# A change to a kernel

A Trainium2 kernel in raw Bass. Each change is traced through the code before it is run; then its result is given, and at the end why.

## The inputs

From the reference program:

~~~python
kernel_name = 'mk_adj_ffn_d1_adj_r2_c61a5a'
~~~

The reference program's inputs, by name, type and shape:

~~~text
x: float32 [8, 1024, 128]
adj: int32 [8, 1024, 1024]
L0_gnn_W: float32 [128, 128]
L0_gnn_a: float32 [1, 256]
L0_ffn_Wr: float32 [128, 8]
L0_ffn_br: float32 [8]
L0_ffn_W1: float32 [8, 128, 128]
L0_ffn_b1: float32 [8, 128]
L0_ffn_g1: float32 [8, 128]
L0_ffn_be1: float32 [8, 128]
L0_ffn_m1: float32 [8, 128]
L0_ffn_v1: float32 [8, 128]
L0_ffn_W2: float32 [8, 128, 128]
L0_ffn_b2: float32 [8, 128]
L0_ffn_g2: float32 [8, 128]
L0_ffn_be2: float32 [8, 128]
L0_ffn_m2: float32 [8, 128]
L0_ffn_v2: float32 [8, 128]
L0_ffn_Wo: float32 [8, 128, 128]
L0_ffn_bo: float32 [8, 128]
~~~

## The kernel

This version passes the check below. Parts that the changes do not touch are left out, as marked.

~~~python
from contextlib import ExitStack
import concourse.bass as bass
from concourse import mybir
P = 128
F32 = mybir.dt.float32
F32R = mybir.dt.float32r
BF16 = mybir.dt.bfloat16
I32 = mybir.dt.int32
ALU = mybir.AluOpType
ACT = mybir.ActivationFunctionType
AX_X = mybir.AxisListType.X
LN_EPS = 1e-5
BN_EPS = 1e-3
SLOPE = 0.2
MASKED = 1e30
LAG = 3
def gat_moe(nc, x, adj, gnn_W, gnn_a, Wr, br, W1, b1, g1, be1, m1, v1, W2, b2, g2, be2, m2, v2, Wo, bo, out):
    B, N, D = x.shape
    E, _, H = W1.shape
    U = N // P
    NT = N // P
    assert B == 8 and U == 8 and E == 8 and D == P and H == P
    TOK = B * P
    HALF = TOK // 2
# ... lines 25 to 27 left out
    with ctx:
        def sb(name, shape, dt=F32):
            return ctx.enter_context(nc.sbuf_tensor(name, shape, dt))
        def sem(name):
            return ctx.enter_context(nc.semaphore(name))
        ident = sb("ident", [P, P])
# ... lines 34 to 38 left out
        h_all = sb("h_all", [P, B, NT, D])
# ... lines 40 to 48 left out
        x1 = sb("x1", [P, 3 * TOK])
# ... lines 50 to 57 left out
        xn_y = sb("xn_y", [P, TOK])
        xT_hi = sb("xT_hi", [P, TOK], F32R)
        xT_lo = sb("xT_lo", [P, TOK], F32R)
        a1 = sb("a1", [P, TOK])
        a1_hi = sb("a1_hi", [P, 2, TOK], F32R)
        a1_lo = sb("a1_lo", [P, 2, TOK], F32R)
        a2 = sb("a2", [P, 2, TOK])
        route_b = sb("route_b", [P, E, P])
        W1_hi = sb("W1_hi", [P, E * H], F32R)
        W1_lo = sb("W1_lo", [P, E * H], F32R)
        W2_hi = sb("W2_hi", [P, E * H], F32R)
        W2_lo = sb("W2_lo", [P, E * H], F32R)
        Wo_sb = sb("Wo_sb", [P, E, D])
        Wr_sb = sb("Wr_sb", [P, E])
        node_sum = sb("node_sum", [P, TOK // 2])
        meanT = sb("meanT", [P, P])
# ... lines 74 to 76 left out
        bn_s = sb("bn_s", [P, 2 * E])
        bn_t = sb("bn_t", [P, 2 * E])
        neg_t2 = sb("neg_t2", [P, E])
        t2_diag = sb("t2_diag", [P, E * E])
        bo_sb = sb("bo_sb", [E, D])
        y_const = sb("y_const", [E, D])
# ... lines 83 to 92 left out
        route = sb("route", [P, E])
        routeT = sb("routeT", [E, P])
        yc_T = sb("yc_T", [P, P])
        pro_x = a2
        pro_xn = xn_y
        pro_xnT = a1
        s2_b = x1[:, TOK:2 * TOK]
        W1_raw = x1[:, 2 * TOK:3 * TOK]
        W2_raw = route_b[:].rearrange("p e h -> p (e h)")
        bank = ctx.enter_context(nc.psum_tensor("bank", [P, 8, 512], F32))
        za = bank[:, 0:2, :].rearrange("p a n -> p (a n)")
        zb = bank[:, 2:4, :].rearrange("p a n -> p (a n)")
        yb = bank[:, 4:6, :].rearrange("p a n -> p (a n)")
        ptb = bank[:, 6, :]
        ob = bank[:, 7, :]
# ... lines 108 to 114 left out
        w_loaded = sem("w_loaded")
# ... lines 116 to 125 left out
        bn_step = sem("bn_step")
        s2_psum = sem("s2_psum")
        s2_ready = sem("s2_ready")
        W1_hi_ready = sem("W1_hi_ready")
        W2_scaled = sem("W2_scaled")
        W2_hi_ready = sem("W2_hi_ready")
        lows_ready = sem("lows_ready")
        yc_psum = sem("yc_psum")
        yc_ready = sem("yc_ready")
        pst = sem("pst")
# ... lines 136 to 140 left out
        pTc = sem("pTc")
        ph = sem("ph")
        phc = sem("phc")
        pl = sem("pl")
        pr = sem("pr")
        prc = sem("prc")
# ... lines 147 to 155 left out
        x1_ready = sem("x1_ready")
# ... lines 157 to 160 left out
        xn_ready = sem("xn_ready")
# ... lines 162 to 165 left out
        meanT_psum = sem("meanT_psum")
# ... lines 167 to 173 left out
        route_ready = sem("route_ready")
        rb_psum = sem("rb_psum")
        rb_ready = sem("rb_ready")
# ... lines 177 to 184 left out
        a1_ready = sem("a1_ready")
        hi1_ready = sem("hi1_ready")
        lo1_ready = sem("lo1_ready")
        z2_ready = sem("z2_ready")
        a2_ready = sem("a2_ready")
        z3_done = sem("z3_done")
        def runs(first, last, v):
            return not isinstance(v, int) or first <= v <= last
        def turn(u, s, lag):
            return (u - 1, s - lag) if s >= lag else (u - 2, s - lag + E)
        def await_turns(eng, semaphore, value):
            if not isinstance(value, int) or value > 0:
                eng.wait_ge(semaphore, value)
        def over_groups(eng, body, last):
            body(1)
            with eng.Fori(2, U) as u:
                body(u)
            for u in range(U, last + 1):
                body(u)
        block = ctx.enter_context(nc.Block())
        @block.sync
        def _(sp):
            def load_tile(u, s, wait):
                n = 8 * u + s
                if wait:
                    sp.wait_ge(mask_ready, n - 1)
                sp.dma_start(adj_t[:, s % 2, :], adj[s, bass.ds(u * P, P), :]).then_inc(adj_loaded[s % 2], 16)
                if not isinstance(n, int) or n >= 4:
                    sp.wait_ge(x1_ready, n - 3)
                sp.dma_start(x_t[:, s % 4, :], x[s, bass.ds(u * P, P), :]).then_inc(xt_loaded[s % 4], 16)
            def load_batch(b):
                if b >= 2:
                    sp.wait_ge(pxn, b - 1)
                sp.dma_start(pro_x[:, b % 2, :].rearrange("p (t d) -> p t d", d=D), x_tiles[b]).then_inc(
                    prox_loaded[b % 2], 16)
            load_batch(0)
            sp.sem_inc(stored, 16)
            sp.dma_start(W_sb[:], gnn_W).then_inc(gnn_loaded, 16)
            sp.dma_start(a_cols[:], gnn_a.rearrange("o (c p) -> p (o c)", c=2), allow_slow_non_contiguous=True).then_inc(gnn_loaded, 16)
            load_batch(1)
            for s in range(2):
                load_tile(0, s, False)
            sp.wait_ge(rows_clear, 1)
            for i, v in enumerate((v1, v2, g1, g2, b1, b2, m1, m2, be1, be2)):
                sp.dma_start(prm_rows[i * E:(i + 1) * E, :], v).then_inc(prm_loaded, 16)
            sp.dma_start(W1_raw.rearrange("p (e h) -> p e h", e=E), W1.rearrange("e d h -> d e h")).then_inc(w_loaded, 16)
            sp.dma_start(route_b[:], W2.rearrange("e d h -> d e h")).then_inc(w_loaded, 16)
            sp.dma_start(Wo_sb[:], Wo.rearrange("e h d -> h e d")).then_inc(w_loaded, 16)
            sp.dma_start(Wr_sb[:], Wr).then_inc(w_loaded, 16)
            sp.dma_start(br_b[:], br.partition_broadcast(P)).then_inc(w_loaded, 16)
            sp.dma_start(bo_sb[:], bo).then_inc(w_loaded, 16)
            for b in range(2, B):
                load_batch(b)
                load_tile(0, b, True)
            def store(g):
                sp.wait_ge(out_ready, g + 1)
                slot = x1[:, bass.ds((g % 3) * TOK, TOK)].rearrange("p (b d) -> p b d", b=B)
                sp.dma_start(out_groups[g] if isinstance(g, int) else
                             out_groups[bass.ds(g, 1)].rearrange("t p b d -> (t p) b d"), slot).then_inc(stored, 16)
            for s in range(8):
                load_tile(1, s, True)
            with sp.Fori(2, U) as u:
                for s in range(8):
                    load_tile(u, s, True)
                store(u - 2)
            store(U - 2)
            store(U - 1)
            sp.wait_ge(stored, 16 * (U + 1))
        @block.gpsimd
        def _(pool):
# ... lines 255 to 263 left out
            def score_table(b):
                pool.wait_ge(prc, b + 1)
                nc.gpsimd.tensor_scalar(neg_r02[:, b], neg_r[:, b], SLOPE, 1.0, ALU.mult, ALU.mult).then_inc(pr02, 1)
            def batch_rstd(b):
                pool.wait_ge(pve, b + 1)
                if b >= 1:
                    pool.wait_ge(pxn, b)
                tt(pro_rstd[:], pro_var[:], minus_half[:, 0:NT], ALU.pow).then_inc(prs, 1)
# ... lines 272 to 284 left out
            tt(bn_t[:], bn_t[:], bn_s[:], ALU.mult).then_inc(bn_step, 1)
            pool.wait_ge(bn_step, 5)
            tt(bn_t[:], bn_t[:], pair[4], ALU.add).then_inc(bn_step, 1)
            pool.wait_ge(bn_step, 6)
            nc.gpsimd.tensor_scalar(neg_t2[:], bn_t[:, E:2 * E], -1.0, None, ALU.mult).then_inc(bn_step, 1)
            nc.gpsimd.tensor_copy(t2_diag[:, 0:E * E:E + 1], bn_t[:, E:2 * E]).then_inc(bn_step, 1)
            for b in range(3, B):
                batch_rstd(b)
                score_table(b - 1)
            score_table(B - 1)
            pool.wait_ge(w_loaded, 16 * 6)
            pool.wait_ge(W1_hi_ready, 1)
            tt(W1_lo[:], W1_raw, W1_hi[:].bitcast(F32), ALU.subtract).then_inc(lows_ready, 1)
            pool.wait_ge(s2_ready, 1)
            tt(W2_raw, W2_raw, s2_b, ALU.mult).then_inc(W2_scaled, 1)
            pool.wait_ge(W2_hi_ready, 1)
            tt(W2_lo[:], W2_raw, W2_hi[:].bitcast(F32), ALU.subtract).then_inc(lows_ready, 1)
            def group_rstd(g):
                pool.wait_ge(var_ready, g + 1)
                if not isinstance(g, int):
                    pool.wait_ge(xn_ready, g)
                nc.gpsimd.tensor_tensor(rstd[:], var_eps[:], minus_half[:, 0:B], ALU.pow).then_inc(rstd_ready, 1)
            def group_sum(g):
                pool.wait_ge(xn_ready, g + 1)
                if not isinstance(g, int):
                    pool.wait_ge(meanT_psum, g)
                tt(node_sum[:], xn_y[:, 0:TOK // 2], xn_y[:, TOK // 2:TOK], ALU.add).then_inc(sum_step, 1)
                pool.wait_ge(sum_step, 3 * g + 1)
                tt(node_sum[:, 0:TOK // 4], node_sum[:, 0:TOK // 4], node_sum[:, TOK // 4:TOK // 2], ALU.add).then_inc(sum_step, 1)
                pool.wait_ge(sum_step, 3 * g + 2)
                tt(node_sum[:, 0:P], node_sum[:, 0:P], node_sum[:, P:2 * P], ALU.add).then_inc(sum_step, 1)
            group_rstd(0)
            group_sum(0)
            with pool.Fori(1, U) as g:
                group_rstd(g)
                group_sum(g)
        @block.scalar
        def _(act):
            def relu1(u, s):
                g, e = turn(u, s, LAG)
                if not runs(0, U - 1, g):
                    return
                k = E * g + e
                act.wait_ge(z1_ready, k + 1)
                await_turns(act, lo1_ready, k)
                nc.scalar.activation(a1[:], za, ACT.Relu, bias=bn_t[:, e:e + 1], scale=bn_s[:, e:e + 1]).then_inc(a1_ready, 1)
            def hi1(u, s):
                g, e = turn(u, s, LAG)
                if not runs(0, U - 1, g):
                    return
                k = E * g + e
                act.wait_ge(a1_ready, k + 1)
                await_turns(act, z2_ready, k - 1)
                nc.scalar.activation(a1_hi[:, e % 2], a1[:], ACT.Copy).then_inc(hi1_ready, 1)
            def copy_pT(u, s, half):
                b = (s - 1) % 8
                m = 8 * u + s - 1
                if not runs(0, 8 * U - 1, m):
                    return
                act.wait_ge(pt_psum, 2 * m + half + 1)
                if half == 0:
                    await_turns(act, o_ready, m)
                nc.scalar.activation(probsT[:, 4 * half:4 * half + 4].rearrange("p t i -> p (t i)"), ptb, ACT.Copy).then_inc(pt_copied, 1)
            def add_edges(u, s):
                if not runs(0, U - 1, u):
                    return
                n = 8 * u + s
                act.wait_ge(adj_loaded[s % 2], 16 * (4 * u + s // 2 + 1))
                await_turns(act, score_ready, n)
                nc.scalar.activation(mask[:], adj_t[:, s % 2, :], ACT.Relu, bias=big[:, 0:1], scale=-MASKED).then_inc(mask_ready, 1)
            def exponentials(u, s):
                if not runs(0, U - 1, u):
                    return
                n = 8 * u + s
                act.wait_ge(score_ready, n + 1)
                await_turns(act, pt_psum, 2 * n)
                nc.scalar.activation(probs[:], score[:], ACT.Exp, bias=row_min[:, s % 2:s % 2 + 1], scale=-1.0,
                                     accum_out=row_sum[:, s % 2:s % 2 + 1]).then_inc(p_ready, 1)
            def step(u, s):
                    n = 8 * u + s
                    g = u - 1
                    relu1(u, s)
                    copy_pT(u, s, 0)
                    if s == LAG and runs(0, U - 1, g):
                        act.wait_ge(meanT_psum, g + 1)
                        nc.scalar.activation(meanT[:], ob[:, 0:P], ACT.Copy).then_inc(meanT_ready, 1)
                    add_edges(u, s)
                    copy_pT(u, s, 1)
                    hi1(u, s)
                    if s == LAG - 1 and runs(0, U - 1, g):
                        act.wait_ge(xT_psum, g + 1)
                        nc.scalar.activation(xT_hi[:], za, ACT.Copy).then_inc(xhi_ready, 1)
                    if s == LAG + 1 and runs(0, U - 1, g):
                        act.wait_ge(rb_psum, g + 1)
                        await_turns(act, a2_ready, 8 * g)
                        nc.scalar.activation(route_b[:].rearrange("p e f -> p (e f)"), za, ACT.Copy).then_inc(rb_ready, 1)
                    exponentials(u, s)
                    if s == LAG and runs(0, U - 1, g):
                        act.wait_ge(loff_ready, g + 1)
                        nc.scalar.activation(route_e[:], logit_off[:], ACT.Exp, accum_out=route_sum[:]).then_inc(re_ready, 1)
            for b in range(B + 1):
                if b < B:
                    act.wait_ge(pT, b + 1)
                    if b >= 1:
                        act.wait_ge(ph, b)
                    nc.scalar.activation(pro_xnT[:], za, ACT.Copy).then_inc(pTc, 1)
                if b >= 1:
                    copy_pT(0, b - 1, 0)
                    if b == 1:
                        act.wait_ge(consts, 4)
                    add_edges(0, b - 1)
                if b < B:
                    act.wait_ge(pr, b + 1)
                    nc.scalar.activation(neg_r[:, b], pro_r, ACT.Copy, scale=-1.0).then_inc(prc, 1)
                if b >= 1:
                    copy_pT(0, b - 1, 1)
                if b < B:
                    act.wait_ge(ph, b + 1)
                    nc.scalar.activation(h_all[:, b], pro_h[:, :, 0:D], ACT.Copy).then_inc(phc, 1)
                if b >= 1:
                    exponentials(0, b - 1)
                if b == 1:
                    act.wait_ge(prm_psum, 1)
                    nc.scalar.activation(prm[:], bank[:, 6, 0:10 * E], ACT.Copy).then_inc(prm_ready, 1)
                if b == 4:
                    act.wait_ge(w_loaded, 16 * 6)
                    nc.scalar.activation(W1_hi[:], W1_raw, ACT.Copy).then_inc(W1_hi_ready, 1)
            act.wait_ge(s2_psum, 1)
            nc.scalar.activation(s2_b, za, ACT.Copy).then_inc(s2_ready, 1)
            act.wait_ge(yc_psum, 1)
            nc.scalar.activation(y_const[:], bank[0:E, 2, 0:D], ACT.Copy).then_inc(yc_ready, 1)
            def iteration(u):
                for s in range(8):
                    if u is not None and not (isinstance(u, int) and u > U and s > 5):
                        step(u, s)
                    if isinstance(u, int) and u == 1 and s == 0:
                        act.wait_ge(W2_scaled, 1)
                        nc.scalar.activation(W2_hi[:], W2_raw, ACT.Copy).then_inc(W2_hi_ready, 1)
            over_groups(act, iteration, U + 1)
        @block.vector
        def _(dve):
# ... lines 426 to 432 left out
            def batch(b):
                return pro_x[:, b % 2, :].rearrange("p (t d) -> p t d", d=D)
# ... lines 435 to 447 left out
            def batch_normalise(b):
                dve.wait_ge(prs, b + 1)
                if b >= 1:
                    dve.wait_ge(pT, b)
                for t in range(NT):
                    last = v.tensor_scalar(xn3[:, t, :], batch(b)[:, t, :], pro_mv[:, t, 0:1], pro_rstd[:, t:t + 1],
                                           ALU.subtract, ALU.mult)
                last.then_inc(pxn, 1)
            def batch_scores(b):
                dve.wait_ge(phc, b + 1)
                v.tensor_scalar(neg_l08[:, b * U:(b + 1) * U], pro_h[:, :, D], -(1.0 - SLOPE), None, ALU.mult).then_inc(pl, 1)
            def x1_tile(um, b):
                return x1[:, bass.ds((um % 3) * TOK + b * D, D)]
            def step(u, s):
                    g = u - 1
                    n = 8 * u + s
                    live = runs(0, U - 1, u)
# ... lines 465 to 512 left out
                    if s == 1 and runs(0, U - 1, g):
                        dve.wait_ge(mv_ready, 8 * g + 8)
                        v.tensor_scalar(var_eps[:], mean_var[:, :, 1], LN_EPS, None, ALU.add).then_inc(var_ready, 1)
                    ge, e = turn(u, s, LAG)
                    if runs(0, U - 1, ge):
                        k = E * ge + e
                        dve.wait_ge(hi1_ready, k + 1)
                        v.tensor_tensor(a1_lo[:, e % 2], a1[:], a1_hi[:, e % 2].bitcast(F32), ALU.subtract).then_inc(lo1_ready, 1)
                    if s == LAG - 1 and runs(0, U - 1, g):
                        dve.wait_ge(xhi_ready, g + 1)
                        v.tensor_tensor(xT_lo[:], za, xT_hi[:].bitcast(F32), ALU.subtract).then_inc(xlo_ready, 1)
                    if s == LAG and runs(0, U - 1, g):
                        dve.wait_ge(lg_psum, g + 1)
                        await_turns(dve, loff_ready, g)
                        v.scalar_tensor_tensor(logits[:], za[:, 0:E], 1.0 / B, br_b[:], ALU.mult, ALU.add).then_inc(lg_ready, 1)
                    if s == LAG and runs(0, U - 1, g):
                        dve.wait_ge(lg_ready, g + 1)
# ... lines 530 to 532 left out
                    if s == LAG + 2 and runs(0, U - 1, u - 2):
                        dve.wait_ge(yT_psum, u - 1)
                        slot = x1[:, bass.ds(((u - 2) % 3) * TOK, TOK)]
                        v.tensor_tensor(slot, slot, za, ALU.add).then_inc(out_ready, 1)
                    if s == LAG + 3 and runs(0, U - 1, g):
                        dve.wait_ge(rT_psum, g + 1)
                        v.tensor_copy(routeT[:], za[0:E, 0:P]).then_inc(rT_ready, 1)
                    if s == LAG + 4 and runs(0, U - 1, g):
                        dve.wait_ge(yc2_psum, g + 1)
                        await_turns(dve, y_ready, g)
                        v.tensor_copy(yc_T[:], za[:, 0:P]).then_inc(yc2_ready, 1)
                    ge, e = turn(u, s, LAG + 1)
                    if runs(0, U - 1, ge):
                        k = E * ge + e
                        dve.wait_ge(z2_ready, k + 1)
                        await_turns(dve, z3_done, k - 1)
                        if e == 0:
                            dve.wait_ge(rb_ready, ge + 1)
                        v.scalar_tensor_tensor(a2[:, e % 2].rearrange("p (b f) -> p b f", b=B),
                                               zb.rearrange("p (b f) -> p b f", b=B), neg_t2[:, e:e + 1],
                                               route_b[:, e:e + 1, :].to_broadcast([P, B, P]),
                                               ALU.max, ALU.mult).then_inc(a2_ready, 1)
                    if s == LAG + 1 and runs(0, U - 1, u - 2):
                        dve.wait_ge(z3_done, 8 * (u - 1))
                        dve.wait_ge(yc2_ready, u - 1)
                        v.tensor_tensor(xn_y[:].rearrange("p (b f) -> p b f", b=B), yb.rearrange("p (b f) -> p b f", b=B),
                                        yc_T[:].unsqueeze(1).to_broadcast([P, B, P]), ALU.add).then_inc(y_ready, 1)
            batch_stats(0)
            for b in range(B + 1):
# ... lines 562 to 571 left out
            def iteration(u):
                for s in range(8):
                    if not (isinstance(u, int) and u > U and s > 5):
                        step(u, s)
            over_groups(dve, iteration, U + 1)
        @block.tensor
        def _(pe):
            mm = nc.tensor.matmul
            pe.wait_ge(ident_ready, 1)
            pe.wait_ge(gnn_loaded, 32)
            nc.tensor.transpose(bank[:, 6, 0:D], W_sb[:], ident[:]).then_inc(WT_psum, 1)
            mm(bank[:, 0, 0:2], W_sb[:], a_cols[:], start=True, stop=True)
            mm(bank[:, 1, 0:P], W_sb[:], a_cols[:, 1:2].to_broadcast([P, P]), start=True, stop=True).then_inc(wl_psum, 1)
            def three(z, w_hi, w_lo, a_hi, a_lo):
                for w, a, first, final in ((w_hi, a_hi, True, False), (w_hi, a_lo, False, False), (w_lo, a_hi, False, True)):
                    for i in range(2):
                        last = mm(z[:, i * HALF:(i + 1) * HALF], w, a[:, i * HALF:(i + 1) * HALF], start=first, stop=final)
                return last
            def transpose_group(src, done):
                for b in range(B):
                    last = nc.tensor.transpose(za[:, b * P:(b + 1) * P], src[:, b * P:(b + 1) * P], ident[:])
                last.then_inc(done, 1)
            def layer1(u, s):
# ... lines 595 to 599 left out
                    pe.wait_ge(xlo_ready, g + 1)
                if s == LAG + 1 and runs(0, U - 1, u - 1):
                    pe.wait_ge(lg_ready, u)
                if s == LAG + 2 and runs(0, U - 1, u - 1):
                    pe.wait_ge(rb_ready, u)
                if s == LAG + 3 and runs(0, U - 1, u - 2):
                    pe.wait_ge(out_ready, u - 1)
                if s == LAG + 4 and runs(0, U - 1, u - 1):
                    pe.wait_ge(rT_ready, u)
                if s == 0 and runs(0, U - 1, u - 2):
                    pe.wait_ge(yc2_ready, u - 1)
                await_turns(pe, a1_ready, k)
                w = slice(e * H, (e + 1) * H)
                three(za, W1_hi[:, w], W1_lo[:, w], xT_hi[:], xT_lo[:]).then_inc(z1_ready, 1)
                return k
            def transpose_probs(u, s, half):
                m = 8 * u + s - 1
                if not runs(0, 8 * U - 1, m):
                    return
                if half == 0:
                    pe.wait_ge(p_ready, m + 1)
                await_turns(pe, pt_copied, 2 * m + half)
                for t in range(4):
                    q = 4 * half + t
                    last = nc.tensor.transpose(ptb[:, t * P:(t + 1) * P], probs[:, q * P:(q + 1) * P], ident[:])
                last.then_inc(pt_psum, 1)
            def layer3(u, s):
                g, e = turn(u, s, LAG + 2)
                if not runs(0, U - 1, g):
                    return
                k = E * g + e
                pe.wait_ge(a2_ready, k + 1)
                if e == 0:
                    await_turns(pe, y_ready, g)
                for i in range(2):
                    last = mm(yb[:, i * HALF:(i + 1) * HALF], Wo_sb[:, e, :], a2[:, e % 2, i * HALF:(i + 1) * HALF],
                              start=(e == 0), stop=(e == E - 1))
                last.then_inc(z3_done, 1)
            def layer2(u, s):
                g, e = turn(u, s, LAG + 1)
                if not runs(0, U - 1, g):
                    return
                k = E * g + e
                pe.wait_ge(lo1_ready, k + 1)
                await_turns(pe, a2_ready, k)
                w = slice(e * H, (e + 1) * H)
                three(zb, W2_hi[:, w], W2_lo[:, w], a1_hi[:, e % 2], a1_lo[:, e % 2]).then_inc(z2_ready, 1)
            def attend(u, s):
                m = 8 * u + s - 1
                b = (s - 1) % 8
                if not runs(0, 8 * U - 1, m):
                    return
                g = u - 1
                pe.wait_ge(pt_copied, 2 * m + 2)
                await_turns(pe, x1_ready, m)
                if s == LAG and runs(0, U - 1, g):
                    pe.wait_ge(meanT_ready, g + 1)
                for t in range(NT):
                    last = mm(ob[:, 0:D], probsT[:, t, :], h_all[:, b, t, :], start=(t == 0), stop=(t == NT - 1))
                last.then_inc(o_ready, 1)
            def step(u, s):
                    g = u - 1
                    k1 = layer1(u, s)
                    mine = runs(0, U - 1, g)
                    transpose_probs(u, s, 0)
                    if s == LAG and mine:
                        pe.wait_ge(sum_step, 3 * g + 3)
                        await_turns(pe, x1_ready, 8 * u + s - 1 if runs(0, 8 * U, 8 * u + s - 1) else 8 * U)
                        nc.tensor.transpose(ob[:, 0:P], node_sum[:, 0:P], ident[:]).then_inc(meanT_psum, 1)
                    layer3(u, s)
                    transpose_probs(u, s, 1)
                    if s >= LAG - 1 and k1 is not None:
                        pe.wait_ge(a1_ready, k1 + 1)
                    if s == LAG - 1 and mine:
                        pe.wait_ge(xn_ready, g + 1)
                        transpose_group(xn_y, xT_psum)
                    if s == LAG and mine:
                        pe.wait_ge(meanT_ready, g + 1)
                        mm(za[:, 0:E], meanT[:], Wr_sb[:], start=True, stop=True).then_inc(lg_psum, 1)
                    if s == LAG + 1 and mine:
                        pe.wait_ge(route_ready, g + 1)
                        for e in range(E):
                            last = mm(za[:, e * P:(e + 1) * P], route[:, e:e + 1].to_broadcast([P, P]), ident[:], start=True, stop=True)
                        last.then_inc(rb_psum, 1)
                    if s == LAG + 2 and runs(0, U - 1, u - 2):
                        pe.wait_ge(y_ready, u - 1)
                        transpose_group(xn_y, yT_psum)
                    if s == LAG + 3 and mine:
                        mm(za[0:E, 0:P], route[:], ident[:], start=True, stop=True).then_inc(rT_psum, 1)
                    if s == LAG + 4 and mine:
                        pe.wait_ge(rT_ready, g + 1)
                        mm(za[:, 0:P], y_const[:], routeT[:], start=True, stop=True).then_inc(yc2_psum, 1)
                    layer2(u, s)
                    attend(u, s)
            for b in range(B + 1):
                if b < B:
# ... lines 696 to 698 left out
                        pe.wait_ge(wl_ready, 2)
                    else:
                        pe.wait_ge(prc, b)
                    for t in range(NT):
                        last = nc.tensor.transpose(za[:, t * P:(t + 1) * P], pro_xn[:, t * D:(t + 1) * D], ident[:])
                    last.then_inc(pT, 1)
                if b >= 1:
# ... lines 706 to 708 left out
                if b < B:
                    pe.wait_ge(pTc, b + 1)
                    for i in range(2):
                        last = mm(pro_r[:, i * HALF:(i + 1) * HALF], wr_bc[:], pro_xnT[:, i * HALF:(i + 1) * HALF], start=True, stop=True)
# ... lines 713 to 715 left out
                if b < B:
                    if b >= 1:
                        pe.wait_ge(phc, b)
                        pe.wait_ge(pl, b)
                    for t in range(NT):
                        last = mm(pro_h[:, t, 0:D + 1], pro_xnT[:, t * P:(t + 1) * P], W_aug[:, 0:D + 1], start=True, stop=True)
                    last.then_inc(ph, 1)
                if b >= 1:
                    attend(0, b - 1)
                if b == 0:
                    pe.wait_ge(prm_loaded, 16 * 10)
                    nc.tensor.transpose(bank[:, 6, 0:P], prm_rows[:], ident[:]).then_inc(prm_psum, 1)
            pe.wait_ge(bn_step, 8)
            pe.wait_ge(prc, B)
            for e in range(E):
                last = mm(za[:, e * P:(e + 1) * P], bn_s[:, E + e:E + e + 1].to_broadcast([P, P]), ident[:], start=True, stop=True)
            last.then_inc(s2_psum, 1)
            pe.wait_ge(w_loaded, 16 * 6)
            pe.wait_ge(phc, B)
            pe.wait_ge(pl, B)
            for e in range(E):
                mm(bank[0:E, 2, 0:D], t2_diag[:, e * E:(e + 1) * E], Wo_sb[:, e, :], start=(e == 0), stop=False)
            mm(bank[0:E, 2, 0:D], ident[0:E, 0:E], bo_sb[:], start=False, stop=True).then_inc(yc_psum, 1)
            def iteration(u):
                for s in range(8):
                    if isinstance(u, int) and u == 1 and s == LAG:
                        pe.wait_ge(lows_ready, 1)
                        pe.wait_ge(s2_ready, 1)
                    if isinstance(u, int) and u == 1 and s == LAG + 1:
                        pe.wait_ge(lows_ready, 2)
                        pe.wait_ge(yc_ready, 1)
                    if not (isinstance(u, int) and u > U and s > 5):
                        step(u, s)
            over_groups(pe, iteration, U + 1)
_INS = ["x", "adj", "L0_gnn_W", "L0_gnn_a", "L0_ffn_Wr", "L0_ffn_br", "L0_ffn_W1", "L0_ffn_b1", "L0_ffn_g1",
        "L0_ffn_be1", "L0_ffn_m1", "L0_ffn_v1", "L0_ffn_W2", "L0_ffn_b2", "L0_ffn_g2", "L0_ffn_be2", "L0_ffn_m2",
        "L0_ffn_v2", "L0_ffn_Wo", "L0_ffn_bo"]
def kernel(**inputs):
# ... lines 754 to 758 left out
    for name in _INS:
        a = np.ascontiguousarray(inputs[name])
        arrays["in_" + name] = a
        args.append(nc.dram_tensor("in_" + name, a.shape, mybir.dt.from_np(a.dtype), kind="ExternalInput").ap())
    out = nc.dram_tensor("out_0", arrays["in_x"].shape, F32, kind="ExternalOutput").ap()
# ... lines 764 to 767 left out
~~~

## The check

Each version is built for the chip and then run in the instruction-level simulator with its race detector on. The run must end, and the outputs must be finite and agree with the reference within bounds. A version can fail by a data race, a semaphore race, a deadlock, NaN or inf, wrong values, a read of memory that it has not written, or a refusal by the build. The simulator fills memory that was never written with NaN and refuses most reads of bytes that still belong to an earlier tile.

## Change 1, to the kernel above

~~~diff
--- before.py
+++ after.py
@@ -58,16 +58,19 @@
         xn_y = sb("xn_y", [P, TOK])
         xT_hi = sb("xT_hi", [P, TOK], F32R)
         xT_lo = sb("xT_lo", [P, TOK], F32R)
-        a1 = sb("a1", [P, TOK])
-        a1_hi = sb("a1_hi", [P, 2, TOK], F32R)
-        a1_lo = sb("a1_lo", [P, 2, TOK], F32R)
-        a2 = sb("a2", [P, 2, TOK])
+        hidden = sb("hidden", [P, 2, TOK])
+        a1, a2 = hidden[:, 0], hidden[:, 1]
+        a1_hi = sb("a1_hi", [P, TOK], F32R)
+        a1_lo = sb("a1_lo", [P, TOK], F32R)
+        a2_hi = sb("a2_hi", [P, TOK], F32R)
+        a2_lo = sb("a2_lo", [P, TOK], F32R)
         route_b = sb("route_b", [P, E, P])
         W1_hi = sb("W1_hi", [P, E * H], F32R)
         W1_lo = sb("W1_lo", [P, E * H], F32R)
         W2_hi = sb("W2_hi", [P, E * H], F32R)
         W2_lo = sb("W2_lo", [P, E * H], F32R)
-        Wo_sb = sb("Wo_sb", [P, E, D])
+        Wo_hi = sb("Wo_hi", [P, E * D], F32R)
+        Wo_lo = sb("Wo_lo", [P, E * D], F32R)
         Wr_sb = sb("Wr_sb", [P, E])
         node_sum = sb("node_sum", [P, TOK // 2])
         meanT = sb("meanT", [P, P])
@@ -93,11 +96,12 @@
         route = sb("route", [P, E])
         routeT = sb("routeT", [E, P])
         yc_T = sb("yc_T", [P, P])
-        pro_x = a2
+        pro_x = hidden
         pro_xn = xn_y
-        pro_xnT = a1
-        s2_b = x1[:, TOK:2 * TOK]
+        pro_xnT = x1[:, TOK:2 * TOK]
+        s2_b = xn_y[:]
         W1_raw = x1[:, 2 * TOK:3 * TOK]
+        Wo_raw = h_all[:, B - 1]
         W2_raw = route_b[:].rearrange("p e h -> p (e h)")
         bank = ctx.enter_context(nc.psum_tensor("bank", [P, 8, 512], F32))
         za = bank[:, 0:2, :].rearrange("p a n -> p (a n)")
@@ -129,7 +133,10 @@
         W1_hi_ready = sem("W1_hi_ready")
         W2_scaled = sem("W2_scaled")
         W2_hi_ready = sem("W2_hi_ready")
-        lows_ready = sem("lows_ready")
+        Wo_hi_ready = sem("Wo_hi_ready")
+        W1_lo_ready = sem("W1_lo_ready")
+        W2_lo_ready = sem("W2_lo_ready")
+        Wo_lo_ready = sem("Wo_lo_ready")
         yc_psum = sem("yc_psum")
         yc_ready = sem("yc_ready")
         pst = sem("pst")
@@ -187,6 +194,8 @@
         lo1_ready = sem("lo1_ready")
         z2_ready = sem("z2_ready")
         a2_ready = sem("a2_ready")
+        hi2_ready = sem("hi2_ready")
+        lo2_ready = sem("lo2_ready")
         z3_done = sem("z3_done")
         def runs(first, last, v):
             return not isinstance(v, int) or first <= v <= last
@@ -229,7 +238,7 @@
                 sp.dma_start(prm_rows[i * E:(i + 1) * E, :], v).then_inc(prm_loaded, 16)
             sp.dma_start(W1_raw.rearrange("p (e h) -> p e h", e=E), W1.rearrange("e d h -> d e h")).then_inc(w_loaded, 16)
             sp.dma_start(route_b[:], W2.rearrange("e d h -> d e h")).then_inc(w_loaded, 16)
-            sp.dma_start(Wo_sb[:], Wo.rearrange("e h d -> h e d")).then_inc(w_loaded, 16)
+            sp.dma_start(Wo_raw, Wo.rearrange("e h d -> h e d")).then_inc(w_loaded, 16)
             sp.dma_start(Wr_sb[:], Wr).then_inc(w_loaded, 16)
             sp.dma_start(br_b[:], br.partition_broadcast(P)).then_inc(w_loaded, 16)
             sp.dma_start(bo_sb[:], bo).then_inc(w_loaded, 16)
@@ -291,33 +300,40 @@
             for b in range(3, B):
                 batch_rstd(b)
                 score_table(b - 1)
+                if b == 5:
+                    pool.wait_ge(Wo_hi_ready, 1)
+                    tt(Wo_lo[:], Wo_raw.rearrange("p e d -> p (e d)"), Wo_hi[:].bitcast(F32), ALU.subtract).then_inc(Wo_lo_ready, 1)
+                if b == 6:
+                    pool.wait_ge(W1_hi_ready, 1)
+                    tt(W1_lo[:], W1_raw, W1_hi[:].bitcast(F32), ALU.subtract).then_inc(W1_lo_ready, 1)
             score_table(B - 1)
-            pool.wait_ge(w_loaded, 16 * 6)
-            pool.wait_ge(W1_hi_ready, 1)
-            tt(W1_lo[:], W1_raw, W1_hi[:].bitcast(F32), ALU.subtract).then_inc(lows_ready, 1)
             pool.wait_ge(s2_ready, 1)
             tt(W2_raw, W2_raw, s2_b, ALU.mult).then_inc(W2_scaled, 1)
             pool.wait_ge(W2_hi_ready, 1)
-            tt(W2_lo[:], W2_raw, W2_hi[:].bitcast(F32), ALU.subtract).then_inc(lows_ready, 1)
+            tt(W2_lo[:], W2_raw, W2_hi[:].bitcast(F32), ALU.subtract).then_inc(W2_lo_ready, 1)
             def group_rstd(g):
                 pool.wait_ge(var_ready, g + 1)
-                if not isinstance(g, int):
-                    pool.wait_ge(xn_ready, g)
+                await_turns(pool, xn_ready, g)
                 nc.gpsimd.tensor_tensor(rstd[:], var_eps[:], minus_half[:, 0:B], ALU.pow).then_inc(rstd_ready, 1)
             def group_sum(g):
                 pool.wait_ge(xn_ready, g + 1)
-                if not isinstance(g, int):
-                    pool.wait_ge(meanT_psum, g)
+                await_turns(pool, meanT_psum, g)
                 tt(node_sum[:], xn_y[:, 0:TOK // 2], xn_y[:, TOK // 2:TOK], ALU.add).then_inc(sum_step, 1)
                 pool.wait_ge(sum_step, 3 * g + 1)
                 tt(node_sum[:, 0:TOK // 4], node_sum[:, 0:TOK // 4], node_sum[:, TOK // 4:TOK // 2], ALU.add).then_inc(sum_step, 1)
                 pool.wait_ge(sum_step, 3 * g + 2)
                 tt(node_sum[:, 0:P], node_sum[:, 0:P], node_sum[:, P:2 * P], ALU.add).then_inc(sum_step, 1)
-            group_rstd(0)
-            group_sum(0)
-            with pool.Fori(1, U) as g:
-                group_rstd(g)
-                group_sum(g)
+            def iteration(u):
+                for s in range(8):
+                    if s == 1 and runs(0, U - 1, u - 1):
+                        group_rstd(u - 1)
+                    if s == 2 and runs(0, U - 1, u - 1):
+                        group_sum(u - 1)
+                    ge, e = turn(u, s, LAG + 1)
+                    if runs(0, U - 1, ge):
+                        pool.wait_ge(hi2_ready, E * ge + e + 1)
+                        tt(a2_lo[:], a2, a2_hi[:].bitcast(F32), ALU.subtract).then_inc(lo2_ready, 1)
+            over_groups(pool, iteration, U + 1)
         @block.scalar
         def _(act):
             def relu1(u, s):
@@ -327,15 +343,23 @@
                 k = E * g + e
                 act.wait_ge(z1_ready, k + 1)
                 await_turns(act, lo1_ready, k)
-                nc.scalar.activation(a1[:], za, ACT.Relu, bias=bn_t[:, e:e + 1], scale=bn_s[:, e:e + 1]).then_inc(a1_ready, 1)
+                nc.scalar.activation(a1, za, ACT.Relu, bias=bn_t[:, e:e + 1], scale=bn_s[:, e:e + 1]).then_inc(a1_ready, 1)
             def hi1(u, s):
                 g, e = turn(u, s, LAG)
                 if not runs(0, U - 1, g):
                     return
                 k = E * g + e
                 act.wait_ge(a1_ready, k + 1)
-                await_turns(act, z2_ready, k - 1)
-                nc.scalar.activation(a1_hi[:, e % 2], a1[:], ACT.Copy).then_inc(hi1_ready, 1)
+                await_turns(act, z2_ready, k)
+                nc.scalar.activation(a1_hi[:], a1, ACT.Copy).then_inc(hi1_ready, 1)
+            def hi2(u, s):
+                g, e = turn(u, s, LAG + 1)
+                if not runs(0, U - 1, g):
+                    return
+                k = E * g + e
+                act.wait_ge(a2_ready, k + 1)
+                await_turns(act, z3_done, k)
+                nc.scalar.activation(a2_hi[:], a2, ACT.Copy).then_inc(hi2_ready, 1)
             def copy_pT(u, s, half):
                 b = (s - 1) % 8
                 m = 8 * u + s - 1
@@ -363,31 +387,35 @@
             def step(u, s):
                     n = 8 * u + s
                     g = u - 1
+                    add_edges(u, s)
                     relu1(u, s)
                     copy_pT(u, s, 0)
                     if s == LAG and runs(0, U - 1, g):
                         act.wait_ge(meanT_psum, g + 1)
                         nc.scalar.activation(meanT[:], ob[:, 0:P], ACT.Copy).then_inc(meanT_ready, 1)
-                    add_edges(u, s)
+                    if s == LAG + 1 and runs(0, U - 1, g):
+                        act.wait_ge(rb_psum, g + 1)
+                        await_turns(act, a2_ready, 8 * g)
+                        nc.scalar.activation(route_b[:].rearrange("p e f -> p (e f)"), zb, ACT.Copy).then_inc(rb_ready, 1)
+                    else:
+                        hi1(u, s)
                     copy_pT(u, s, 1)
-                    hi1(u, s)
+                    if s == LAG + 1 and runs(0, U - 1, g):
+                        hi1(u, s)
                     if s == LAG - 1 and runs(0, U - 1, g):
                         act.wait_ge(xT_psum, g + 1)
                         nc.scalar.activation(xT_hi[:], za, ACT.Copy).then_inc(xhi_ready, 1)
-                    if s == LAG + 1 and runs(0, U - 1, g):
-                        act.wait_ge(rb_psum, g + 1)
-                        await_turns(act, a2_ready, 8 * g)
-                        nc.scalar.activation(route_b[:].rearrange("p e f -> p (e f)"), za, ACT.Copy).then_inc(rb_ready, 1)
                     exponentials(u, s)
                     if s == LAG and runs(0, U - 1, g):
                         act.wait_ge(loff_ready, g + 1)
                         nc.scalar.activation(route_e[:], logit_off[:], ACT.Exp, accum_out=route_sum[:]).then_inc(re_ready, 1)
+                    hi2(u, s)
             for b in range(B + 1):
                 if b < B:
                     act.wait_ge(pT, b + 1)
                     if b >= 1:
                         act.wait_ge(ph, b)
-                    nc.scalar.activation(pro_xnT[:], za, ACT.Copy).then_inc(pTc, 1)
+                    nc.scalar.activation(pro_xnT, za, ACT.Copy).then_inc(pTc, 1)
                 if b >= 1:
                     copy_pT(0, b - 1, 0)
                     if b == 1:
@@ -400,6 +428,8 @@
                     copy_pT(0, b - 1, 1)
                 if b < B:
                     act.wait_ge(ph, b + 1)
+                    if b == B - 1:
+                        act.wait_ge(Wo_lo_ready, 1)
                     nc.scalar.activation(h_all[:, b], pro_h[:, :, 0:D], ACT.Copy).then_inc(phc, 1)
                 if b >= 1:
                     exponentials(0, b - 1)
@@ -408,11 +438,13 @@
                     nc.scalar.activation(prm[:], bank[:, 6, 0:10 * E], ACT.Copy).then_inc(prm_ready, 1)
                 if b == 4:
                     act.wait_ge(w_loaded, 16 * 6)
+                    nc.scalar.activation(Wo_hi[:], Wo_raw.rearrange("p e d -> p (e d)"), ACT.Copy).then_inc(Wo_hi_ready, 1)
+                if b == 5:
+                    act.wait_ge(yc_psum, 1)
+                    nc.scalar.activation(y_const[:], ob[0:E, D:2 * D], ACT.Copy).then_inc(yc_ready, 1)
                     nc.scalar.activation(W1_hi[:], W1_raw, ACT.Copy).then_inc(W1_hi_ready, 1)
             act.wait_ge(s2_psum, 1)
             nc.scalar.activation(s2_b, za, ACT.Copy).then_inc(s2_ready, 1)
-            act.wait_ge(yc_psum, 1)
-            nc.scalar.activation(y_const[:], bank[0:E, 2, 0:D], ACT.Copy).then_inc(yc_ready, 1)
             def iteration(u):
                 for s in range(8):
                     if u is not None and not (isinstance(u, int) and u > U and s > 5):
@@ -458,6 +490,19 @@
                 v.tensor_scalar(neg_l08[:, b * U:(b + 1) * U], pro_h[:, :, D], -(1.0 - SLOPE), None, ALU.mult).then_inc(pl, 1)
             def x1_tile(um, b):
                 return x1[:, bass.ds((um % 3) * TOK + b * D, D)]
+            def gate2(u, s):
+                ge, e = turn(u, s, LAG + 1)
+                if not runs(0, U - 1, ge):
+                    return
+                k = E * ge + e
+                dve.wait_ge(z2_ready, k + 1)
+                await_turns(dve, lo2_ready, k)
+                if e == 0:
+                    dve.wait_ge(rb_ready, ge + 1)
+                v.scalar_tensor_tensor(a2.rearrange("p (b f) -> p b f", b=B),
+                                       zb.rearrange("p (b f) -> p b f", b=B), neg_t2[:, e:e + 1],
+                                       route_b[:, e:e + 1, :].to_broadcast([P, B, P]),
+                                       ALU.max, ALU.mult).then_inc(a2_ready, 1)
             def step(u, s):
                     g = u - 1
                     n = 8 * u + s
@@ -513,11 +558,13 @@
                     if s == 1 and runs(0, U - 1, g):
                         dve.wait_ge(mv_ready, 8 * g + 8)
                         v.tensor_scalar(var_eps[:], mean_var[:, :, 1], LN_EPS, None, ALU.add).then_inc(var_ready, 1)
+                    if s != LAG + 1:
+                        gate2(u, s)
                     ge, e = turn(u, s, LAG)
                     if runs(0, U - 1, ge):
                         k = E * ge + e
                         dve.wait_ge(hi1_ready, k + 1)
-                        v.tensor_tensor(a1_lo[:, e % 2], a1[:], a1_hi[:, e % 2].bitcast(F32), ALU.subtract).then_inc(lo1_ready, 1)
+                        v.tensor_tensor(a1_lo[:], a1, a1_hi[:].bitcast(F32), ALU.subtract).then_inc(lo1_ready, 1)
                     if s == LAG - 1 and runs(0, U - 1, g):
                         dve.wait_ge(xhi_ready, g + 1)
                         v.tensor_tensor(xT_lo[:], za, xT_hi[:].bitcast(F32), ALU.subtract).then_inc(xlo_ready, 1)
@@ -541,17 +588,8 @@
                         dve.wait_ge(yc2_psum, g + 1)
                         await_turns(dve, y_ready, g)
                         v.tensor_copy(yc_T[:], za[:, 0:P]).then_inc(yc2_ready, 1)
-                    ge, e = turn(u, s, LAG + 1)
-                    if runs(0, U - 1, ge):
-                        k = E * ge + e
-                        dve.wait_ge(z2_ready, k + 1)
-                        await_turns(dve, z3_done, k - 1)
-                        if e == 0:
-                            dve.wait_ge(rb_ready, ge + 1)
-                        v.scalar_tensor_tensor(a2[:, e % 2].rearrange("p (b f) -> p b f", b=B),
-                                               zb.rearrange("p (b f) -> p b f", b=B), neg_t2[:, e:e + 1],
-                                               route_b[:, e:e + 1, :].to_broadcast([P, B, P]),
-                                               ALU.max, ALU.mult).then_inc(a2_ready, 1)
+                    if s == LAG + 1:
+                        gate2(u, s)
                     if s == LAG + 1 and runs(0, U - 1, u - 2):
                         dve.wait_ge(z3_done, 8 * (u - 1))
                         dve.wait_ge(yc2_ready, u - 1)
@@ -582,8 +620,8 @@
             nc.tensor.transpose(bank[:, 6, 0:D], W_sb[:], ident[:]).then_inc(WT_psum, 1)
             mm(bank[:, 0, 0:2], W_sb[:], a_cols[:], start=True, stop=True)
             mm(bank[:, 1, 0:P], W_sb[:], a_cols[:, 1:2].to_broadcast([P, P]), start=True, stop=True).then_inc(wl_psum, 1)
-            def three(z, w_hi, w_lo, a_hi, a_lo):
-                for w, a, first, final in ((w_hi, a_hi, True, False), (w_hi, a_lo, False, False), (w_lo, a_hi, False, True)):
+            def three(z, w_hi, w_lo, a_hi, a_lo, clear=True, close=True):
+                for w, a, first, final in ((w_hi, a_hi, clear, False), (w_hi, a_lo, False, False), (w_lo, a_hi, False, close)):
                     for i in range(2):
                         last = mm(z[:, i * HALF:(i + 1) * HALF], w, a[:, i * HALF:(i + 1) * HALF], start=first, stop=final)
                 return last
@@ -600,8 +638,6 @@
                     pe.wait_ge(xlo_ready, g + 1)
                 if s == LAG + 1 and runs(0, U - 1, u - 1):
                     pe.wait_ge(lg_ready, u)
-                if s == LAG + 2 and runs(0, U - 1, u - 1):
-                    pe.wait_ge(rb_ready, u)
                 if s == LAG + 3 and runs(0, U - 1, u - 2):
                     pe.wait_ge(out_ready, u - 1)
                 if s == LAG + 4 and runs(0, U - 1, u - 1):
@@ -628,13 +664,11 @@
                 if not runs(0, U - 1, g):
                     return
                 k = E * g + e
-                pe.wait_ge(a2_ready, k + 1)
+                pe.wait_ge(lo2_ready, k + 1)
                 if e == 0:
                     await_turns(pe, y_ready, g)
-                for i in range(2):
-                    last = mm(yb[:, i * HALF:(i + 1) * HALF], Wo_sb[:, e, :], a2[:, e % 2, i * HALF:(i + 1) * HALF],
-                              start=(e == 0), stop=(e == E - 1))
-                last.then_inc(z3_done, 1)
+                w = slice(e * D, (e + 1) * D)
+                three(yb, Wo_hi[:, w], Wo_lo[:, w], a2_hi[:], a2_lo[:], e == 0, e == E - 1).then_inc(z3_done, 1)
             def layer2(u, s):
                 g, e = turn(u, s, LAG + 1)
                 if not runs(0, U - 1, g):
@@ -642,8 +676,10 @@
                 k = E * g + e
                 pe.wait_ge(lo1_ready, k + 1)
                 await_turns(pe, a2_ready, k)
+                if e == 0:
+                    pe.wait_ge(rb_ready, g + 1)
                 w = slice(e * H, (e + 1) * H)
-                three(zb, W2_hi[:, w], W2_lo[:, w], a1_hi[:, e % 2], a1_lo[:, e % 2]).then_inc(z2_ready, 1)
+                three(zb, W2_hi[:, w], W2_lo[:, w], a1_hi[:], a1_lo[:]).then_inc(z2_ready, 1)
             def attend(u, s):
                 m = 8 * u + s - 1
                 b = (s - 1) % 8
@@ -666,7 +702,14 @@
                         pe.wait_ge(sum_step, 3 * g + 3)
                         await_turns(pe, x1_ready, 8 * u + s - 1 if runs(0, 8 * U, 8 * u + s - 1) else 8 * U)
                         nc.tensor.transpose(ob[:, 0:P], node_sum[:, 0:P], ident[:]).then_inc(meanT_psum, 1)
-                    layer3(u, s)
+                    if s == LAG + 1 and mine:
+                        pe.wait_ge(route_ready, g + 1)
+                        await_turns(pe, a2_ready, 8 * g)
+                        for e in range(E):
+                            last = nc.tensor.transpose(zb[:, e * P:(e + 1) * P], route[:, e:e + 1].to_broadcast([P, P]), ident[:])
+                        last.then_inc(rb_psum, 1)
+                    else:
+                        layer2(u, s)
                     transpose_probs(u, s, 1)
                     if s >= LAG - 1 and k1 is not None:
                         pe.wait_ge(a1_ready, k1 + 1)
@@ -676,11 +719,6 @@
                     if s == LAG and mine:
                         pe.wait_ge(meanT_ready, g + 1)
                         mm(za[:, 0:E], meanT[:], Wr_sb[:], start=True, stop=True).then_inc(lg_psum, 1)
-                    if s == LAG + 1 and mine:
-                        pe.wait_ge(route_ready, g + 1)
-                        for e in range(E):
-                            last = mm(za[:, e * P:(e + 1) * P], route[:, e:e + 1].to_broadcast([P, P]), ident[:], start=True, stop=True)
-                        last.then_inc(rb_psum, 1)
                     if s == LAG + 2 and runs(0, U - 1, u - 2):
                         pe.wait_ge(y_ready, u - 1)
                         transpose_group(xn_y, yT_psum)
@@ -689,7 +727,9 @@
                     if s == LAG + 4 and mine:
                         pe.wait_ge(rT_ready, g + 1)
                         mm(za[:, 0:P], y_const[:], routeT[:], start=True, stop=True).then_inc(yc2_psum, 1)
-                    layer2(u, s)
+                    layer3(u, s)
+                    if s == LAG + 1 and mine:
+                        layer2(u, s)
                     attend(u, s)
             for b in range(B + 1):
                 if b < B:
@@ -722,27 +762,27 @@
                     last.then_inc(ph, 1)
                 if b >= 1:
                     attend(0, b - 1)
+                if b == 5:
+                    pe.wait_ge(bn_step, 8)
+                    pe.wait_ge(w_loaded, 16 * 6)
+                    for e in range(E):
+                        mm(ob[0:E, D:2 * D], t2_diag[:, e * E:(e + 1) * E], Wo_raw[:, e, :], start=(e == 0), stop=False)
+                    mm(ob[0:E, D:2 * D], ident[0:E, 0:E], bo_sb[:], start=False, stop=True).then_inc(yc_psum, 1)
                 if b == 0:
                     pe.wait_ge(prm_loaded, 16 * 10)
                     nc.tensor.transpose(bank[:, 6, 0:P], prm_rows[:], ident[:]).then_inc(prm_psum, 1)
-            pe.wait_ge(bn_step, 8)
             pe.wait_ge(prc, B)
             for e in range(E):
-                last = mm(za[:, e * P:(e + 1) * P], bn_s[:, E + e:E + e + 1].to_broadcast([P, P]), ident[:], start=True, stop=True)
+                last = nc.tensor.transpose(za[:, e * P:(e + 1) * P], bn_s[:, E + e:E + e + 1].to_broadcast([P, P]), ident[:])
             last.then_inc(s2_psum, 1)
-            pe.wait_ge(w_loaded, 16 * 6)
-            pe.wait_ge(phc, B)
-            pe.wait_ge(pl, B)
-            for e in range(E):
-                mm(bank[0:E, 2, 0:D], t2_diag[:, e * E:(e + 1) * E], Wo_sb[:, e, :], start=(e == 0), stop=False)
-            mm(bank[0:E, 2, 0:D], ident[0:E, 0:E], bo_sb[:], start=False, stop=True).then_inc(yc_psum, 1)
             def iteration(u):
                 for s in range(8):
                     if isinstance(u, int) and u == 1 and s == LAG:
-                        pe.wait_ge(lows_ready, 1)
+                        pe.wait_ge(W1_lo_ready, 1)
                         pe.wait_ge(s2_ready, 1)
                     if isinstance(u, int) and u == 1 and s == LAG + 1:
-                        pe.wait_ge(lows_ready, 2)
+                        pe.wait_ge(W2_lo_ready, 1)
+                        pe.wait_ge(Wo_lo_ready, 1)
                         pe.wait_ge(yc_ready, 1)
                     if not (isinstance(u, int) and u > U and s > 5):
                         step(u, s)
~~~

### Trace

1. The diff, in order.
- SBUF: `hidden` holds `a1` and `a2`; `a1_hi`/`a1_lo` become single buffers; `a2_hi`, `a2_lo`, `Wo_hi`, `Wo_lo` are new; `Wo_sb` goes.
- Aliases: `pro_x` is `hidden`, `pro_xnT` is x1 slot 1, `s2_b` is `xn_y`, `Wo_raw` is `h_all[:, 7]`.
- Semaphores: `lows_ready` splits into three; `Wo_hi_ready`, `hi2_ready`, `lo2_ready` are new.
- sync: Wo is loaded into `Wo_raw`.
- gpsimd: Wo_lo at b=5, W1_lo at b=6, and a per-step `a2_lo` in an unrolled `iteration`.
- scalar: `hi1` waits for `z2_ready` k, `hi2` is new, `add_edges` moves first, route_b comes from `zb`, `y_const` is copied at b=5 from `ob[0:E, D:2 * D]` (bank 7).
- vector: `gate2` moves earlier, except at s=4.
- tensor: layer 3 becomes `three`; the route broadcast goes into `zb`; layer2 and layer3 swap; the y_const matmuls move to b=5, bank 7; broadcasts become transposes.

2. Space. Before: a1 4 KiB, a1_hi 8, a1_lo 8, a2 8, Wo_sb 4, giving 32 KiB. After: hidden 8, four split tiles 16, Wo_hi and Wo_lo 8, giving 32 KiB. No growth.

3. Is `Wo_raw` overwritten too early? Its readers are ACT (`Wo_hi`, b=4), Pool (`Wo_lo`), and PE (y_const, b=5). ACT writes `h_all[:, 7]` after `ph` 8 and `Wo_lo_ready` 1. `ph` 8 comes from PE matmuls issued after the b=5 ones, and the Trainium skill's tensor engine page says MATMULs complete in program order. `Wo_lo` waited on `Wo_hi_ready`. All three readers are covered.

4. Other aliases. `s2_b` overwrites pro_xn after `s2_psum`, which follows the last `pT` transposes on PE. The next printed use of xn_y belongs to group 0 and hangs on Pool's `group_rstd(0)`, after `W2_hi_ready`, itself after `W2_scaled`; so the s2 read is finished. x1 slot 1 is reused for group 1, whose o_ready follows all prologue `ph` reads on PE. W1_raw, slot 2, is reused at group 2; PE had waited on `W1_lo_ready` at u=1, s=3, long before the z2 results that vector consumes. These hold.

5. Single-buffered hidden splits. For k=0: relu1, hi1 (z2 wait skipped), lo1, layer2 on `lo1_ready` 1. For k=1: hi1 waits `z2_ready` 1, so layer2 of k=0 has read `a1_hi` and `a1_lo`; lo1 waits `hi1_ready` 2 and inherits that. For a2: gate2 k waits `lo2_ready` k; that Pool op waited on `hi2_ready` k, so both readers of the old a2 are done. hi2 k waits `z3_done` k, so a2_hi and a2_lo are free. The last, k=63, follows the same counts.

6. Does the new order deadlock at s=4, middle u? PE: layer1, first transposes, rb transposes into `zb` (after `a2_ready` 8g, gated at s=3), second transposes, `a1_ready`, layer3 (its `lo2_ready` is from s=3), then layer2 e=0 on `rb_ready`. ACT: add_edges, relu1, copy 0, rb copy, copy 1, then hi1 e=1 waiting for `z2_ready` 8g+1, which that layer2 gives. Vector does lo1 after hi1 and then gate2 e=0; hi2 ends the ACT step, after it. No cycle. At s=2 Pool waits in group_sum for xn_ready; gate2 needs only the s=1 lo2, issued before it. The printed lines show no cycle; parts of vector's step and of layer1 are left out.

7. Prologue at b=5: does ACT's `yc_psum` wait close a loop? PE reaches y_const after attend(0,4), m=3, which needs `pt_copied` 8; ACT's copy_pT(0,4,1) gives that earlier in b=5. `bn_step` 8 is issued by Pool before its b=3 loop, and `w_loaded` 96 was already met for ACT at b=4. Pool's `W1_hi_ready` wait at b=6 comes after `batch_rstd(6)`, so vector's earlier work is not held. No loop is visible.

8. Transposes with a broadcast input compute in.T against identity, so `out[i,j]` is `route[j,e]`, as the old matmul did. fp32 output to PSUM is allowed. Layer2 then opens with start=True. Values agree.

9. Bank 7 at b=5: is it free when the y_const matmuls write it? PE issues:
`last = mm(ob[:, 0:D], probsT[:, t, :], h_all[:, b, t, :], ...)` then `last.then_inc(o_ready, 1)`, and directly
`pe.wait_ge(bn_step, 8)`, `pe.wait_ge(w_loaded, 16 * 6)`, `mm(ob[0:E, D:2 * D], t2_diag..., start=(e == 0), stop=False)`.
`ob` is `bank[:, 7, :]`. The attend wrote columns 0..127 on all partitions; y_const writes columns 128..255 on partitions 0..7. Bytes differ; bank and quadrant 0 are the same.

10. Who consumes columns 0..127 and when? attend waits `await_turns(pe, x1_ready, m)` before writing ob, so the consumer raises `x1_ready`. The consuming statement is in left-out vector lines, but ACT's printed step reads ob only for meanT and y_const, and GpSimd cannot read PSUM; vector remains. For m=3 that read starts once `o_ready` is 4 and ends with `x1_ready` 4.

11. Do the two waits order it? `bn_step` 8 is Pool's parameter work; `w_loaded` counts DMAs. Neither follows vector's read of m=3. The latest vector read known complete is m=2, from attend's own `x1_ready` 3. So eight K=128 matmuls and the bias matmul can run in bank 7 while vector reads it for m=3. By then both waits are already met on a normal schedule, so PE proceeds as vector is released by the same o_ready.

12. Is disjointness of columns enough? The Trainium skill's PSUM page says no: two engines on the same bank and 32-partition quadrant collide even at disjoint columns, a TensorE write against a VectorE read included, and guarding should be by bank and quadrant. The meanT transpose into ob does carry an x1_ready wait; the old y_const block waited on `phc` and `pl` for bank 2. The moved block drops both and gains no wait for bank 7's reader.

13. The later side: ACT reads `ob[0:E, D:2 * D]` after `yc_psum`. The next attend, m=4, needs `pt_copied` 10, issued by ACT after that copy, so PE's next write is ordered. ACT's read against vector's m=3 read is also unordered, a second exposure of the same kind. Accumulation bits are safe, since attend's group had stopped before y_const's start.

14. Weighing: buffers, counts and order hold on the printed lines. The fault is PE's y_const write into bank 7 beside vector's read of the m=3 attention output, with no wait between. It is met in the prologue and is likely on the ordinary schedule. The forecast is a PSUM bank conflict, counted as a data race.

Verdict before the run: it fails with a data race (chance of passing: 19 in 100).

### Result

The version failed with a data race.

~~~text
PsumBankConflict: PSUM bank conflict (core 0): DVE READ(bank) and the earlier PE WRITE(bank) both use PSUM bank 7, partitions 0-31, and nothing orders them: the earlier instruction is PE instruction #184 and engine DVE is only synchronized with PE instructions through #176.
Prior Instruction I-2514 :  PE Matmult out=[dt.float32@bank_set+3712:[[4096, 8], [1, 128]]] in=[dt.float32@h_all_set+8064:[[8192, 128], [1, 128]], dt.float32@t2_diag_set+56:[[64, 128], [1, 8]]] start_tensor_calc=False stop_tensor_calc=False tile_size=(128, 32) tile_position=(0, 0) 
Current Instruction I-1492 : DVE TensorScalarPtr wait:S[xt_loaded3]>=16 out=[dt.float32@x1_set+384:[[3072, 128], [1, 128]]] in=[dt.float32@bank_set+3584:[[4096, 128], [1, 128]], dt.float32@row_rcp_set+1:[[2, 128], [1, 1]], dt.float32@x_t_set+384:[[512, 128], [1, 128]]] op0=AluOpType.mult reverse0=False op1=AluOpType.add reverse1=False apply_transpose=False is_tensor_scalar_addr=False is_scalar_tensor_tensor=True is_tensor_tensor_scan=False negate_second_output=False  update:S[x1_ready]++1
~~~

## Trying a fix

Steps 9 to 12 found this fault. Prior I-2514 is a `t2_diag` matmul, PE #184, writing bank 7. Current DVE I-1492 makes the m=3 `x1_ready` increment, synchronized only through PE #176. `ptb` is free after `attend`; its next writer must wait for `yc_ready`.

~~~diff
--- before.py
+++ after.py
@@ -442,5 +442,5 @@
                 if b == 5:
                     act.wait_ge(yc_psum, 1)
-                    nc.scalar.activation(y_const[:], ob[0:E, D:2 * D], ACT.Copy).then_inc(yc_ready, 1)
+                    nc.scalar.activation(y_const[:], ptb[0:E, 0:D], ACT.Copy).then_inc(yc_ready, 1)
                     nc.scalar.activation(W1_hi[:], W1_raw, ACT.Copy).then_inc(W1_hi_ready, 1)
             act.wait_ge(s2_psum, 1)
@@ -743,4 +743,6 @@
                         last = nc.tensor.transpose(za[:, t * P:(t + 1) * P], pro_xn[:, t * D:(t + 1) * D], ident[:])
                     last.then_inc(pT, 1)
+                    if b == 6:
+                        pe.wait_ge(yc_ready, 1)
                 if b >= 1:
                     if b == 2:
@@ -767,6 +769,6 @@
                     pe.wait_ge(w_loaded, 16 * 6)
                     for e in range(E):
-                        mm(ob[0:E, D:2 * D], t2_diag[:, e * E:(e + 1) * E], Wo_raw[:, e, :], start=(e == 0), stop=False)
-                    mm(ob[0:E, D:2 * D], ident[0:E, 0:E], bo_sb[:], start=False, stop=True).then_inc(yc_psum, 1)
+                        mm(ptb[0:E, 0:D], t2_diag[:, e * E:(e + 1) * E], Wo_raw[:, e, :], start=(e == 0), stop=False)
+                    mm(ptb[0:E, 0:D], ident[0:E, 0:E], bo_sb[:], start=False, stop=True).then_inc(yc_psum, 1)
                 if b == 0:
                     pe.wait_ge(prm_loaded, 16 * 10)
~~~

`attend(0, 4)` waits for `pt_copied` 8, so ACT has finished with bank 6 before the y_const matmuls. The wait at b=6 protects ACT's y_const read from later probability transposes. It should not deadlock: those transposes already need `p_ready` 5, just before that copy on ACT. The risks are left-out prologue lines that use bank 6 differently and a second fault behind this early one, such as a deadlock in the reordered loop. Chance of passing: 80 in 100.

The patched version passed the check.

The run confirms that moving y_const to `ptb` with the `yc_ready` wait passes the check; the version was not run on a chip. The patch cures the fault: y_const leaves bank 7. It also makes PE's later b=6 work wait for ACT's copy. No run tested that wait alone. Keeping bank 7 and waiting for `x1_ready` 4 after `attend` is another place, though its safety from deadlock rests on left-out vector lines.

## Why change 1 failed

The rule is from the Trainium skill's PSUM page: two engines in one bank and quadrant at once collide even at disjoint columns. Before the change, y_const used bank 2, after the prologue loop, behind `phc` and `pl` at B. A chip would be harmed if the two overlap: error 1004 and wrong data in the read (not run).

The trace in hindsight. The trace's forecast was right, and steps 9 to 12 decided it. The message confirms the reader that step 10 inferred from left-out vector lines: a DVE instruction that raises `x1_ready`. Step 13's second exposure, ACT's `y_const` read beside DVE's m=3 read, is not named by the message. It rests partly on left-out vector order, and the patched version lacks it because ACT reads bank 6. The passing run supports steps 3 to 8 for the lines that the patched version shares.

To carry over. When a matmul is moved into a PSUM bank that another engine still drains, look for a wait on that drain covering the whole bank and quadrant; using other columns of the bank does not replace it.
